# A change to a kernel

A Trainium2 kernel in raw Bass. Each change is traced through the code before it is run; then its result is given, and at the end why.

## The inputs

From the reference program:

~~~python
kernel_name = 'mk_adaln_d1_jaxref_r4_33bfbf'
_drawn_inputs = setup_inputs
def setup_inputs(seed: int=0):
    np.random.seed(seed)
    _w = jnp.asarray
    def _L0_attn_setup():
        import jax, jax.numpy as jnp
        import numpy as np
        EPS = 1.1920929e-07
        def _rms(x):
            return x * jax.lax.rsqrt(jnp.mean(x * x, axis=-1, keepdims=True) + EPS)
        key = jax.random.key(seed)
        k0, k1, k2, k3 = jax.random.split(key, 4)
        B, S, D, DFF = (4, 512, 512, 2048)
        x = jax.random.normal(k0, (B, S, D), dtype=jnp.float32)
        w_qkv = jax.random.normal(k1, (3 * D, D), dtype=jnp.float32) * 0.02
        w_swiglu = jax.random.normal(k2, (2 * DFF, D), dtype=jnp.float32) * 0.02
        w_out = jax.random.normal(k3, (D, DFF), dtype=jnp.float32) * 0.02
        return {'x': x, 'w_qkv': w_qkv, 'w_swiglu': w_swiglu, 'w_out': w_out}
    _L0_attn_in = _L0_attn_setup()
    def _L0_ffn_setup():
        import jax, jax.numpy as jnp
        import numpy as np
        K = 2
        def gelu(v):
            return jax.nn.gelu(v, approximate=False)
        key = jax.random.key(seed)
        ks = jax.random.split(key, 10)
        B, S, D, H, E = (4, 512, 512, 256, 8)
        SH = 2 * H
        u = lambda k_, shape, b: jax.random.uniform(k_, shape, jnp.float32, -b, b)
        return {'x': jax.random.normal(ks[0], (B, S, D), jnp.float32), 'gate_w': u(ks[1], (D, E), 1.0 / D), 'w1': u(ks[2], (E, D, H), 1.0 / D), 'b1': u(ks[3], (E, H), 1.0 / np.sqrt(D)), 'w2': u(ks[4], (E, H, D), 1.0 / H), 'b2': u(ks[5], (E, D), 1.0 / np.sqrt(H)), 'shared_w1': u(ks[6], (D, SH), 1.0 / D), 'shared_b1': u(ks[7], (SH,), 1.0 / np.sqrt(D)), 'shared_w2': u(ks[8], (SH, D), 1.0 / SH), 'shared_b2': u(ks[9], (D,), 1.0 / np.sqrt(SH))}
    _L0_ffn_in = _L0_ffn_setup()
    _L0_c = _w((lambda *s: np.random.randn(*s).astype(np.float32) * 0.05)(2, 512))
    _L0_wmod = _w((lambda *s: np.random.randn(*s).astype(np.float32) * 0.05)(512, 6 * 512) * 512 ** (-0.5))
    _d = {'L0_attn_x': _L0_attn_in['x'], 'L0_attn_w_qkv': _L0_attn_in['w_qkv'], 'L0_attn_w_swiglu': _L0_attn_in['w_swiglu'], 'L0_attn_w_out': _L0_attn_in['w_out'], 'L0_ffn_gate_w': _L0_ffn_in['gate_w'], 'L0_ffn_w1': _L0_ffn_in['w1'], 'L0_ffn_b1': _L0_ffn_in['b1'], 'L0_ffn_w2': _L0_ffn_in['w2'], 'L0_ffn_b2': _L0_ffn_in['b2'], 'L0_ffn_shared_w1': _L0_ffn_in['shared_w1'], 'L0_ffn_shared_b1': _L0_ffn_in['shared_b1'], 'L0_ffn_shared_w2': _L0_ffn_in['shared_w2'], 'L0_ffn_shared_b2': _L0_ffn_in['shared_b2'], 'L0_c': _L0_c, 'L0_wmod': _L0_wmod}
    _x0 = _d['L0_attn_x']
    _d['L0_attn_x'] = jax.random.normal(jax.random.fold_in(jax.random.key(seed), 1), (2, 2048, 512), dtype=_x0.dtype)
    del _x0
    return _d
def setup_inputs(seed=0):
    import zlib
    import numpy as np
    out = dict(_drawn_inputs(seed))
    spreads = {}
    factors = {'L0_attn_w_qkv': 8.0,
     'L0_attn_w_swiglu': 8.0,
     'L0_attn_w_out': 8.0,
     'L0_ffn_gate_w': 170.887,
     'L0_ffn_w1': 200.0,
     'L0_ffn_b1': 200.0,
     'L0_ffn_w2': 187.852,
     'L0_ffn_b2': 200.0,
     'L0_ffn_shared_w1': 200.0,
     'L0_ffn_shared_b1': 200.0,
     'L0_ffn_shared_w2': 200.0,
     'L0_ffn_shared_b2': 200.0}
    for name, (base, spread) in spreads.items():
        noise = np.random.default_rng([zlib.crc32(name.encode()), seed]).standard_normal(out[name].shape)
        drawn = base * np.exp(spread * noise) if base else spread * noise
        out[name] = jnp.asarray(drawn.astype(out[name].dtype))
    for name, factor in factors.items():
        out[name] = (out[name] * factor).astype(out[name].dtype)
    return out
~~~

## The kernel

This version passes the check below. Parts that the changes do not touch are left out, as marked.

~~~python
from collections import namedtuple
from contextlib import ExitStack
import math
import concourse.bass as bass
from concourse import mybir
F32 = mybir.dt.float32
F32R = mybir.dt.float32r
I32 = mybir.dt.int32
U32 = mybir.dt.uint32
ALU = mybir.AluOpType
ACT = mybir.ActivationFunctionType
AX_X = mybir.AxisListType.X
P = 128
# ... lines 14 to 27 left out
def build(nc, x, x_tok, c, wmod, w_qkv, w_swi, w_sh, w_exp, b1s, b1r, b2r, b2s, gate_w, ident, tri, rank, tokid, ebase,
          thr, jota, list0, zrows, out):
    NT = x.shape[0]
    D = x.shape[2] // TT * P
# ... lines 32 to 34 left out
    E = gate_w.shape[1] // NC
    N = NT * TT
# ... lines 37 to 47 left out
    NSLOT = (2 * N + E * (P - 1)) // P
    REGION = N
    EXP_W = 4 * MOE_W
    LIST_ROWS = list0.shape[0]
    assert NC == 4 and NB_SEQ == 2 and NB == 8 and NB_S == 4 and E == 8 and HC == 2 and NSUB == 4
    assert LIST_ROWS >= E * REGION + (NSLOT - E) * P + P
    def place(j):
        return (j + 5) % NB
    QKV0, B0, C0, S0, R0 = 0, 4, 12, 20, 24
    R_ORDER = (2, 3, 4, 5, 0, 1, 6, 7)
    y_dram = nc.dram_tensor("y_scratch", (NT, P, CHW), F32, kind="Internal").ap()
    r1_dram = nc.dram_tensor("residual_1", (N, D), F32, kind="Internal").ap()
    x1_dram = nc.dram_tensor("residual_2", (N, D), F32, kind="Internal").ap()
    h_dram = nc.dram_tensor("h_rows", (N + P, 2 * D), F32, kind="Internal").ap()
    list_dram = nc.dram_tensor("slot_list", (LIST_ROWS, 2), U32, kind="Internal").ap()
    mod_dram = nc.dram_tensor("mod_rows", (6, NB_SEQ, D), F32, kind="Internal").ap()
    ctx = ExitStack()
    with ctx:
        def at(name, kb, shape, dt=F32):
            return nc.alloc_sbuf_tensor_at(name, shape, dt, offset=BASE + int(kb * KB))
        def sem(name):
            return ctx.enter_context(nc.semaphore(name))
        def sems(suffix, names):
            return namedtuple("Sems", names)(*[sem(f"{n}_{suffix}") for n in names.split()])
        w_blk = at("w_blk", 32, [P, NB, 2, SWI_W], F32R)
        w_shr = at("w_shr", 96, [P, NB_S, 2, MOE_W], F32R)
        w_rt = at("w_rt", 0, [P, E, EXP_W], F32R)
        k_t, q_t, kv_t, wc_t = [at(n, 8 * i, [P, CHW]) for i, n in enumerate(("k_t", "q_t", "kv_t", "wc_t"))]
        hT = at("hT", 0, [P, CHW])
        hrow = at("hrow", 8, [P, NSUB, 2 * D])
        cb1, sbb, gbb, gb_t = [at(n, 24 + 2 * i, [P, D]) for i, n in enumerate(("cb1", "sbb", "gbb", "gb_t"))]
        tab_g = at("tab_g", 0, [P, NSLOT, E])
        tab_h = at("tab_h", 3, [P, NSLOT, E])
        raw = [at(f"raw{i}", 128 + 6 * i, [P, SWI_W]) for i in range(2)]
        x_t = at("x_t", 140, [P, CHW])
        x_hi = at("x_hi", 148, [P, CHW], F32R)
        x_lo = at("x_lo", 156, [P, CHW], F32R)
        x_a = at("x_a", 164, [P, CHW])
        sq_t = at("sq_t", 172, [P, CHW])
        wv_t = at("wv_t", 180, [P, CHW])
        sum_x, sum_qk, rs_x, nt_x, rs_qk = [at(n, 188 + 2 * i, [P, TT])
                                           for i, n in enumerate(("sum_x", "sum_qk", "rs_x", "nt_x", "rs_qk"))]
        nt_qk = sum_qk
        r_t = at("r_t", 164, [P, NSUB, D])
        act_t = at("act_t", 172, [P, 2, TT])
        s_t = at("s_t", 176, [P, 2, TT])
        s_hi = at("s_hi", 180, [P, 3, TT], F32R)
        s_lo = at("s_lo", 186, [P, 3, TT], F32R)
        ga_t = [at(f"ga_t{q}", 192 + 2 * q, [P, D]) for q in range(NB_SEQ)]
        a1_t = at("a1_t", 196, [P, D])
        b1_t = at("b1_t", 198, [P, D])
        tmp = [at(f"tmp{i}", 200 + 2 * i, [P, D]) for i in range(2)]
# ... lines 100 to 106 stand in the diff
        xT_lo = at("xT_lo", 184, [P, 2, D], F32R)
        gT_hi = at("gT_hi", 188, [P, 2, H], F32R)
        gT_lo = at("gT_lo", 190, [P, 2, H], F32R)
        o_t = [at(f"o_t{i}", 164 + 2 * i, [P, D]) for i in range(3)]
        small = [204 * KB]
        def sm(name, shape, dt=F32):
            n = 4
            for s in shape[1:]:
                n *= s
            t = nc.alloc_sbuf_tensor_at(name, shape, dt, offset=BASE + small[0])
# ... lines 117 to 125 stand in the diff
        c_e = sm("c_e", [P, NC * NB_SEQ])
        id2 = sm("id2", [NB_SEQ, NB_SEQ])
        carry_kv = sm("carry_kv", [P, NC])
        carry_w = sm("carry_w", [P, NC])
        eps_t = sm("eps_t", [P, 3])
        eps_ln, eps_rms, seed_shift = eps_t[:, 0:1], eps_t[:, 1:2], eps_t[:, 2:3]
        gw_t = sm("gw_t", [P, NC * E])
        b1s_t = sm("b1s_t", [P, NB_S])
        rank_t = sm("rank_t", [P, E])
        tokid_t = sm("tokid_t", [P, NT * NSUB])
        ebase_t = sm("ebase_t", [P, E])
        stat = sm("stat", [P, NSUB, 6])
        mv = sm("mv", [P, NSUB, 2])
        var_t = sm("var_t", [P, NSUB])
        half_t = sm("half_t", [P, NSUB], I32)
        rstd = sm("rstd", [P, NSUB])
        sqv = sm("sqv", [P, NSUB])
        prev = sm("prev", [P, NSUB, E])
        lg, eq, top1, lg2, top2, mask, slot_f = [
            at(n, 198 + i / 8, [P, NSUB, E]) for i, n in enumerate(("lg", "eq", "top1", "lg2", "top2", "mask", "slot_f"))]
        m1, m2, fst, th = [sm(n, [P, NSUB]) for n in ("m1", "m2", "fst", "th")]
# ... lines 147 to 153 stand in the diff
        thr_t = at("thr_t", 6, [P, N // P])
        jota_t = at("jota_t", 6.25, [P, NSLOT])
        tab_c = at("tab_c", 6.75, [P, E, N // P])
        tab_f = at("tab_f", 24, [P, 3, NSLOT])
        tab = sm("tab", [P, 2, NSLOT], I32)
        bank = [ctx.enter_context(nc.psum_tensor(f"bank{i}", [P, TT], F32)) for i in range(8)]
        b_qk, b_x = bank[6], bank[7]
        const_in, c_in, id2_in = sem("const_in"), sem("c_in"), sem("id2_in")
        wmod_in = [sem(f"wmod_in{v}") for v in range(6)]
        raw_in = [sem("raw_in0"), sem("raw_in1")]
        raw_sw = [sem("raw_sw0"), sem("raw_sw1")]
        w_hi_ok, w_ok = sem("w_hi_ok"), sem("w_ok")
        ones_ok, carry_ok, keep_ok = sem("ones_ok"), sem("carry_ok"), sem("keep_ok")
        c_exp, c_silu = sem("c_exp"), sem("c_silu")
        mod_mm, mod_row, mod_tr, mod_cp, mod_ok = [sem(n) for n in ("mod_mm", "mod_row", "mod_tr", "mod_cp", "mod_ok")]
        mod_st, setup_v = sem("mod_st"), sem("setup_v")
        xa_in, x_in, r_in = sem("xa_in"), sem("x_in"), sem("r_in")
        r_st, x1_st, out_st = sem("r_st"), sem("x1_st"), sem("out_st")
        xh_ok, xl_ok = sem("xh_ok"), sem("xl_ok")
        y_st, hT_st, pad_st = sem("y_st"), sem("hT_st"), sem("pad_st")
        hr_st = [sem(f"hr_st{g}") for g in range(NSUB)]
        LN = "sum0 mean_mm d_ok dsq_ok sum1 var_mm seed_ok rstd_ok dr_ok h_ok"
        na = sems("norm_a", LN + " hsq_ok sum2 rms_mm rrms_ok n_ok seedr_ok")
        a = sems("qkv", "mm x_used kq_ev ksum k_mm seed_k rk_ok kn_ok w_ok qsum q_mm seed_q rq_ok qn_ok e_ok wv_ok "
                        "scan_ok carry den_ok seed_y y0_ok y_ok")
        act_chain, pool_chain, dve_chain = sem("act_chain"), sem("pool_chain"), sem("dve_chain")
        ffn = {p: sems(p, "up act_ok s_ok sh_ok sl_ok dn ev_ok") for p in "bcs"}
        bc_in, r0_ok = sem("bc_in"), sem("r0_ok")
        n2 = sems("norm_2", "h_ok x1_ok tr_ok hT_ok logit_mm rows_ok lt_mm d_ok th_ok mask_ok rk_mm pos_ok "
# ... lines 183 to 190 stand in the diff
        def ch(t, m):
            return t[:, m * TT:(m + 1) * TT]
        def rows(t):
            return t[:, :].rearrange("p (c n) -> p c n", c=NC)
        def over_chunks(t):
            return t[:, :].rearrange("p (o n) -> p o n", o=1).broadcast_to([P, NC, TT])
        def vec(t, v, m):
            return mod_t[:, t, v * NC + m:v * NC + m + 1]
        CA, SA = 0, 1
        halves = [slice(0, CHW // 2), slice(CHW // 2, CHW)]
        wmod_bufs = [k_t, q_t, wv_t, kv_t, wc_t, k_t]
        def tokens(dram, t):
            return dram[t * TT:(t + 1) * TT, :].rearrange("(g p) d -> p g d", p=P)
        def piece_of(i):
            if i < B0:
                return w_qkv[i], w_blk[:, 1 + i, 0, :], w_blk[:, 1 + i, 1, :], SWI_W
            if i < S0:
                j = i - B0
                p = place(j % NB)
                return w_swi[j], w_blk[:, p, 0, :], w_blk[:, p, 1, :], SWI_W
            if i < R0:
                j = i - S0
                return w_sh[j], w_shr[:, j, 0, :], w_shr[:, j, 1, :], MOE_W
            e, part = R_ORDER[(i - R0) // 2], (i - R0) % 2
            n = H if part == 0 else D
# ... lines 216 to 221 stand in the diff
            def piece(i):
                if i >= 2:
                    sp.wait_ge(w_ok, i - 1)
                src, _, _, n = piece_of(i)
                sp.dma_start(raw[i % 2][:, 0:n], src).then_inc(raw_in[i % 2], 16)
            def load_xa(t):
                sp.dma_start(x_a[:, :], x[t]).then_inc(xa_in, 16)
            def load_wmod(k):
                sp.dma_start(wmod_bufs[k][:, :], wmod[MOD_ORDER[k]]).then_inc(wmod_in[k], 16)
            def store_mod(k):
                sp.wait_ge(mod_row, k + 1)
                sp.dma_start(mod_dram[MOD_ORDER[k]], wmod_bufs[k][0:NB_SEQ, 0:D]).then_inc(mod_st, 16)
            sp.dma_start(c_t[:, :], c).then_inc(c_in, 16)
            load_xa(0)
            sp.dma_start(id2[:, :], ident[0:NB_SEQ, 0:NB_SEQ]).then_inc(id2_in, 16)
            for k in range(2):
                load_wmod(k)
            piece(0)
            piece(1)
            for k in (2, 3, 4):
                load_wmod(k)
            store_mod(0)
            sp.wait_ge(mod_tr, 1)
            sp.wait_ge(mod_st, 16)
            load_wmod(5)
            piece(2)
            sp.wait_ge(na.dr_ok, NC)
            load_xa(1)
            piece(3)
            for k in range(1, 6):
                store_mod(k)
            piece(4)
            piece(5)
            sp.dma_start(list_dram, list0).then_inc(pad_st, 16)
            sp.dma_start(h_dram[N:N + P, :], zrows).then_inc(pad_st, 16)
            for dst, src in ((ident_t, ident), (tri_t, tri), (gw_t, gate_w), (b1s_t, b1s), (rank_t, rank),
                             (tokid_t, tokid), (ebase_t, ebase)):
                sp.dma_start(dst[:, :], src).then_inc(const_in, 16)
            for t in range(NT):
                u = t + 1
                if u + 1 < NT:
                    sp.wait_ge(na.dr_ok, NC * (u + 1))
# ... lines 264 to 310 left out
            def second_norm_out(u):
                for g in range(NSUB):
                    sp.wait_ge(n2.h_ok, NSUB * u + g + 1)
                    at_row = u * TT + g * P
                    sp.dma_start(h_dram[at_row:at_row + P, :], hrow[:, g, :]).then_inc(hr_st[g], 16)
# ... lines 316 to 322 left out
            def load_gain(q):
                sp.dma_start(gbs_t[:, :], mod_dram[V_GB, q:q + 1, :].broadcast_to([P, D])).then_inc(gs_in, 16)
            def hT_out(u):
                sp.wait_ge(n2.hT_ok, NSUB * (u + 1))
                sp.dma_start(y_dram[u], hT[:, :]).then_inc(hT_st, 16)
            for q in range(NB_SEQ):
                if q == 0:
                    sp.wait_ge(y_st, 16 * NT)
                for t in range(T_SEQ * q, T_SEQ * (q + 1)):
                    if t >= 1:
                        second_norm_out(t - 1)
                    if t == T_SEQ * q:
                        load_bcast(cb1, V_CB, q)
                        load_bcast(sbb, V_SB, q)
                        load_bcast(gb_t, V_GB, q)
                        sp.dma_start(gbb[:, :], b2s.broadcast_to([P, D])).then_inc(bc_in, 16)
                    if t >= 1:
                        hT_out(t - 1)
                    nxt = ("c", t + 2) if t + 2 < NT else ("s", t + 2 - NT)
                    next_x(*nxt)
            second_norm_out(LAST)
            sp.wait_ge(ffn["c"].s_ok, NB * NT)
            load_gain(0)
            hT_out(LAST)
            sp.wait_ge(hT_st, 16 * NT)
            sp.wait_ge(n2.logit_mm, NT)
            sp.dma_start(thr_t[:, :], thr).then_inc(tb_in, 16)
            sp.dma_start(jota_t[:, :], jota).then_inc(tb_in, 16)
            for t in range(NT):
                if t + 2 < NT:
                    next_x("s", t + 2)
                if t == LAST:
                    sp.wait_ge(ffn["s"].up, NB_S * NT)
                    sp.dma_start(b2r_t[:, :], b2r).then_inc(b2r_in, 16)
                sp.wait_ge(ffn["s"].ev_ok, NSUB * (t + 1))
                sp.dma_start(tokens(out, t), r_t[:, :, :]).then_inc(out_st, 16)
                sp.wait_ge(out_st, 16 * (t + 1))
                if t < LAST:
                    load_r(x1_dram, t + 1)
                if t == T_SEQ - 1:
                    load_gain(1)
                    sp.wait_ge(ffn["c"].ev_ok, NSUB * NT)
                    sp.wait_ge(n2.cnt_mm, 1)
# ... lines 366 to 378 stand in the diff
        @block.gpsimd
        def _(pool):
            def split_piece(i):
                _, hi, lo, n = piece_of(i)
                if i < SP_PIECES:
                    pool.wait_ge(raw_in[i % 2], 16 * (i // 2 + 1))
                else:
                    pool.wait_ge(raw_sw[i % 2], 16 * ((i - SP_PIECES) // 2 + 1))
                src = raw[i % 2][:, 0:n]
                if i >= R0:
                    src = src.rearrange("p (m n) -> p m n", n=hi.shape[2])
                nc.gpsimd.tensor_scalar(hi, src, 1.0, 1.0, ALU.mult, ALU.mult).then_inc(w_hi_ok, 1)
                pool.wait_ge(w_hi_ok, i + 1)
                nc.gpsimd.tensor_tensor(lo, src, hi.bitcast(F32), ALU.subtract).then_inc(w_ok, 1)
            def fetch(i):
                pool.wait_ge(w_ok, i - 1)
                src, _, _, n = piece_of(i)
                pool.dma_start(raw[i % 2][:, 0:n], src).then_inc(raw_sw[i % 2], 16)
            n_chain = [0]
            def chunk_sum(dst, src, ready, before, done):
                for m in range(1, NC):
                    if ready is not None:
                        pool.wait_ge(ready, before + m + 1)
                    ins = nc.gpsimd.tensor_tensor(dst[:, :], ch(src, 0) if m == 1 else dst[:, :], ch(src, m), ALU.add)
                    if m < NC - 1:
                        n_chain[0] += 1
                        ins.then_inc(pool_chain, 1)
                        pool.wait_ge(pool_chain, n_chain[0])
                    else:
                        ins.then_inc(done, 1)
            def sum_x0(u):
                pool.wait_ge(xa_in, 16 * (u + 1))
                chunk_sum(sum_x, x_a, None, 0, na.sum0)
            def sum_d(u):
                chunk_sum(sum_x, sq_t, na.dsq_ok, NC * u, na.sum1)
            def sum_h(u):
                chunk_sum(sum_x, sq_t, na.hsq_ok, NC * u, na.sum2)
            for i in range(3):
                split_piece(i)
            pool.wait_ge(na.rms_mm, 1)
            sum_x0(1)
            split_piece(3)
            sum_d(1)
# ... lines 422 to 449 left out
                    split_piece(5)
            split_piece(6)
            fetch(8)
            split_piece(7)
            fetch(9)
            pool.wait_ge(a.x_used, NC * NT)
            for i in range(8, C0):
                split_piece(i)
                fetch(i + 2)
            for j in range(NB):
                pool.wait_ge(ffn["b"].dn, NB * LAST + j + 1)
                split_piece(C0 + j)
                fetch(C0 + j + 2)
            def to_lists(u):
                pool.wait_ge(n2.pos_ok, u + 1)
                if u == 0:
                    pool.wait_ge(pad_st, 32)
                for s in range(NSUB):
                    for k in range(2):
                        pool.indirect_dma_start(
                            list_dram, bass.IndirectOffsetOnAxis(ap=pos[:, 2 * s + k:2 * s + k + 1], axis=0),
                            pay[:, s, k, :].bitcast(U32), None).then_inc(lst_st, 16)
            for u in range(LAST - 1):
                to_lists(u)
            for j, freed in enumerate((0, 1, 2, 2)):
                pool.wait_ge(ffn["c"].dn, NB * LAST + freed + 1)
                split_piece(S0 + j)
                fetch(S0 + j + 2)
            for i in range(R0, R0 + 4):
                pool.wait_ge(ffn["c"].dn, NB * LAST + (5 if i < R0 + 2 else 6))
                split_piece(i)
                fetch(i + 2)
            to_lists(LAST - 1)
            for i in range(R0 + 4, R0 + 8):
                pool.wait_ge(ffn["c"].dn, NB * NT)
                split_piece(i)
                fetch(i + 2)
            to_lists(LAST)
            pool.wait_ge(n2.tab_ok, 1)
            for g in range(NSUB):
                pool.wait_ge(hr_st[g], 16 * NT)
            for i in range(R0 + 8, R0 + 12):
# ... lines 492 to 504 stand in the diff
                    pool.wait_ge(sc_st, 16 * j)
# ... lines 506 to 512 stand in the diff
                pool.wait_ge(hr_st[g], 16 * NT)
            pool.wait_ge(pad_st, 32)
            gather(0)
            gather(1)
            for j in range(4):
                pool.wait_ge(ffn["s"].dn, NB_S * LAST + 2 + 2 * (j // 2))
                split_piece(R0 + 12 + j)
                if j < 2:
# ... lines 521 to 530 stand in the diff
                nc.tensor.matmul(dst, w[:, 0, col:col + P], rhs_hi, start=start, stop=False)
                nc.tensor.matmul(dst, w[:, 0, col:col + P], rhs_lo, start=False, stop=False)
                return nc.tensor.matmul(dst, w[:, 1, col:col + P], rhs_hi, start=False, stop=stop)
            def by_tokens(dst, lhs_hi, lhs_lo, w, col, start, stop):
                nc.tensor.matmul(dst, lhs_hi, w[:, 0, col:col + D], start=start, stop=False)
                nc.tensor.matmul(dst, lhs_hi, w[:, 1, col:col + D], start=False, stop=False)
                return nc.tensor.matmul(dst, lhs_lo, w[:, 0, col:col + D], start=False, stop=stop)
            def from_x(dst, w, col, first_of_tile=None):
                for m in range(NC):
                    if first_of_tile is not None:
                        pe.wait_ge(xl_ok, first_of_tile + m + 1)
                    ins = product(dst, w, ch(x_hi, m), ch(x_lo, m), col + m * P, m == 0, m == NC - 1)
                return ins
            def mean(dst, src):
                return nc.tensor.matmul(dst[:, :], mean_w[:, :], src[:, :], start=True, stop=True)
            def modulate(v):
                pe.wait_ge(wmod_in[v], 16)
                for k in range(NC):
                    ins = nc.tensor.matmul(bank[v % 5][0:NB_SEQ, :], c_t[:, k * NB_SEQ:(k + 1) * NB_SEQ],
                                           wmod_bufs[v][:, k * D:(k + 1) * D], start=(k == 0), stop=(k == NC - 1))
                ins.then_inc(mod_mm, 1)
            def rows_to_columns(v):
                pe.wait_ge(mod_row, v + 1)
                for m in range(NC):
                    at_ = (v * NC + m) * NB_SEQ
                    ins = nc.tensor.transpose(b_qk[:, at_:at_ + NB_SEQ], wmod_bufs[v][0:NB_SEQ, m * P:(m + 1) * P],
                                              id2[:, :])
                ins.then_inc(mod_tr, 1)
            def norm_mean(u):
                pe.wait_ge(na.sum0, u)
                mean(b_x, sum_x).then_inc(na.mean_mm, 1)
            def norm_var(u):
                pe.wait_ge(na.sum1, u)
                mean(b_x, sum_x).then_inc(na.var_mm, 1)
            def norm_rms(u):
                pe.wait_ge(na.sum2, u)
                mean(b_x, sum_x).then_inc(na.rms_mm, 1)
            def mean_of_chunks(dst, src, ready=None):
                for m in range(NC):
                    if ready is not None:
                        pe.wait_ge(ready, m + 1)
                    ins = nc.tensor.matmul(dst[:, :], mean_w[:, :], ch(src, m), start=(m == 0), stop=(m == NC - 1))
                return ins
# ... lines 574 to 596 left out
            for t in range(NT):
                u = t + 1
                first, stage1, stage2 = t == 0, u + 1 < NT, u < NT
                for o in range(NQKV - 3):
                    if first and o % 3 == 0:
                        pe.wait_ge(w_ok, o // 3 + 1)
# ... lines 603 to 616 left out
                pe.wait_ge(w_ok, NC)
# ... lines 618 to 632 left out
            def up2(p, t, s):
                f = ffn[p]
                w = w_blk[:, place(s), :, :]
                if t == 0:
                    pe.wait_ge(w_ok, (B0 if p == "b" else C0) + s + 1)
# ... lines 638 to 644 left out
            def up1(t, s):
                f = ffn["s"]
                if t == 0:
                    pe.wait_ge(w_ok, S0 + s + 1)
# ... lines 649 to 665 left out
            def rows_to_hT(u, g):
# ... lines 667 to 671 left out
                ins.then_inc(n2.tr_ok, 1)
# ... lines 673 to 684 left out
            def ranks_of(u):
                pe.wait_ge(n2.mask_ok, u + 1)
                nc.tensor.matmul(b_x[:, 0:NSUB * E], tri_t[:, :], mask[:, :, :], start=True, stop=False)
# ... lines 688 to 697 left out
                for t in range(NT):
                    for s in range(NB + 2):
                        if s < NB:
                            up2(p, t, s)
                        if s >= 2:
                            down(p, t, s - 2, w_blk[:, place(s - 2), :, :], 2 * QKV_W, NB)
                        if p == "c":
                            if t >= 2 and s == 0:
                                logits_to_tokens(t - 2)
                            if t >= 2 and s == 2:
                                ranks_of(t - 2)
                            if t >= 1 and 3 <= s < 7:
                                if s == 3 and t >= 2:
                                    pe.wait_ge(n2.pos_ok, t - 1)
                                rows_to_hT(t - 1, s - 3)
                            if t >= 1 and s == 7:
                                logits(t - 1)
            pe.wait_ge(ffn["c"].s_ok, NB * NT)
            for t in range(NT):
                for s in range(NB_S + 2):
                    if s < NB_S:
                        up1(t, s)
                    if s >= 2:
                        down("s", t, s - 2, w_shr[:, s - 2, :, :], QKV_W, NB_S)
                    if (t, s) == (0, 0):
                        logits_to_tokens(LAST - 1)
                    if (t, s) == (0, 2):
                        ranks_of(LAST - 1)
                    if (t, s) in ((0, 4), (0, 5), (1, 1), (1, 2)):
                        g = ((0, 4), (0, 5), (1, 1), (1, 2)).index((t, s))
                        if g == 0:
                            pe.wait_ge(n2.pos_ok, LAST)
                        rows_to_hT(LAST, g)
                    if (t, s) == (1, 4):
                        logits(LAST)
                    if (t, s) == (2, 0):
                        logits_to_tokens(LAST)
                    if (t, s) == (2, 3):
                        ranks_of(LAST)
                    if (t, s) == (3, 1):
                        pe.wait_ge(n2.pos_ok, NT)
                        nc.tensor.matmul(b_x[:, 0:E], mean_w[:, :], prev[:, 0, :], start=True,
# ... lines 740 to 750 stand in the diff
                if j in (0, 1, 2, 6, 7):
                    pe.wait_ge(w_ok, {0: R0 + 10, 1: R0 + 12, 2: R0 + 12, 6: R0 + 14, 7: R0 + 16}[j])
                pe.wait_ge(rt.xl_ok, j + 1)
                if j >= 2:
                    pe.wait_ge(rt.u_ok, j - 1)
                for m in range(NC):
                    tok = slice(m * P, (m + 1) * P)
                    at_ = e * EXP_W + m * 2 * H
                    nc.tensor.matmul(bank_u[j % 2][:, 0:2 * H], xT_hi[:, j % 2, tok], w_flat[:, bass.ds(at_, 2 * H)],
                                     start=(m == 0), stop=False)
                    ins = nc.tensor.matmul(bank_u[j % 2][:, 0:H], xT_lo[:, j % 2, tok], w_flat[:, bass.ds(at_, H)],
                                           start=False, stop=(m == NC - 1))
                ins.then_inc(rt.up, 1)
            def slot_turn(j):
                pe.wait_ge(rt.gl_ok, j + 1)
                if j >= 2:
                    pe.wait_ge(rt.gl_lo, j - 1)
                for m in range(HC):
                    ins = nc.tensor.transpose(bank_g[j % 2][:, m * P:(m + 1) * P], gl_t[:, j % 2, m * P:(m + 1) * P],
                                              ident_t[:, :])
                ins.then_inc(rt.gt_ok, 1)
            def slot_down(j, e):
                pe.wait_ge(rt.gl_lo, j + 1)
                if j >= 2:
                    pe.wait_ge(rt.o1_ok, j - 1)
                for m in range(HC):
                    tok = slice(m * P, (m + 1) * P)
                    hi = w_flat[:, bass.ds(e * EXP_W + 2 * MOE_W + m * 2 * D, D)]
                    lo = w_flat[:, bass.ds(e * EXP_W + 2 * MOE_W + m * 2 * D + D, D)]
                    nc.tensor.matmul(bank_o[j % 2][:, :], gT_hi[:, j % 2, tok], hi, start=(m == 0), stop=False)
                    nc.tensor.matmul(bank_o[j % 2][:, :], gT_hi[:, j % 2, tok], lo, start=False, stop=False)
                    ins = nc.tensor.matmul(bank_o[j % 2][:, :], gT_lo[:, j % 2, tok], hi, start=False,
                                           stop=(m == HC - 1))
                ins.then_inc(rt.dn, 1)
            w_flat = w_rt[:, :, :].rearrange("p e n -> p (e n)")
            pe.wait_ge(n2.tab_ok, 1)
            pe.wait_ge(ffn["s"].ev_ok, NSUB * NT)
            pe.wait_ge(ffn["s"].act_ok, NB_S * NT)
            def expert(j):
                return pe.value_load(tab[0:1, 1, j:j + 1], min_val=0, max_val=E - 1)
            slot_rows(0)
            e_now = expert(0)
            slot_up(0, e_now)
            slot_rows(1)
            for j in range(NSLOT):
                if j + 2 < NSLOT:
                    slot_rows(j + 2)
                slot_turn(j)
                if j + 1 < NSLOT:
# ... lines 800 to 804 left out
        def _(act):
# ... lines 806 to 881 left out
            def exp_k(t):
                act.wait_ge(a.kn_ok, t + 1)
                nc.scalar.activation(k_t[:, :], k_t[:, :], ACT.Exp, scale=-0.5).then_inc(a.w_ok, 1)
# ... lines 885 to 938 left out
            def take_hT(u, g):
                act.wait_ge(n2.tr_ok, NSUB * u + g + 1)
# ... lines 941 to 992 left out
            bank_x, bank_g = bank[4:6], bank[2:4]
            def slot_x(j):
                act.wait_ge(rt.tr_ok, j + 1)
                if j >= 2:
                    act.wait_ge(rt.up, j - 1)
                nc.scalar.activation(xT_hi[:, j % 2, :], bank_x[j % 2][:, :], ACT.Copy).then_inc(rt.xh_ok, 1)
            slot_x(0)
            slot_x(1)
            for j in range(NSLOT):
                act.wait_ge(rt.u_ok, j + 1)
                if j >= 2:
                    act.wait_ge(rt.gt_ok, j - 1)
                nc.scalar.activation(gl_t[:, j % 2, :], u_t[:, j % 2, :], ACT.Gelu).then_inc(rt.gl_ok, 1)
                if j + 2 < NSLOT:
                    slot_x(j + 2)
                act.wait_ge(rt.gt_ok, j + 1)
                if j >= 2:
                    act.wait_ge(rt.dn, j - 1)
                nc.scalar.activation(gT_hi[:, j % 2, :], bank_g[j % 2][:, 0:H], ACT.Copy).then_inc(rt.gh_ok, 1)
        @block.vector
        def _(dve):
# ... lines 1014 to 1113 left out
            def tail_0(t):
                for k, half in enumerate(halves):
# ... lines 1116 to 1128 left out
            def k_times_v(t, m, stage2):
                if m == 0:
                    if stage2:
                        dve.wait_ge(a.qsum, t + 1)
                    dve.wait_ge(a.w_ok, t + 1)
# ... lines 1134 to 1239 left out
            def second_norm(u, g):
                if u > 0:
                    dve.wait_ge(hr_st[g], 16 * u)
                    dve.wait_ge(n2.tr_ok, NSUB * (u - 1) + g + 1)
# ... lines 1244 to 1254 left out
            def first_max(onehot, src, top):
                then(nc.vector.reduce_max(top[:, :], src[:, :, :], axis=AX_X))
                then(nc.vector.tensor_tensor(eq[:, :, :], src[:, :, :], wide(top), ALU.is_equal))
                then(nc.vector.tensor_tensor(eq[:, :, :], eq[:, :, :], ranks, ALU.mult))
                then(nc.vector.reduce_max(fst[:, :], eq[:, :, :], axis=AX_X))
# ... lines 1260 to 1276 left out
            def positions(u):
# ... lines 1278 to 1284 left out
                for k, onehot in enumerate((top1, top2)):
                    then(nc.vector.tensor_tensor(eq[:, :, :], onehot[:, :, :], slot_f[:, :, :], ALU.mult))
                    then(nc.vector.reduce_sum(pos_f[:, :, k], eq[:, :, :], axis=AX_X))
                    nc.vector.tensor_copy(pay[:, :, k, 0].bitcast(U32), ids)
# ... lines 1289 to 1304 left out
            tokens_row = jota_t[:, :].rearrange("p (j o) -> p j o", o=1).broadcast_to([P, NSLOT, E])
            def table():
# ... lines 1307 to 1311 left out
                then(nc.vector.reduce_sum(nt_e[:, :], tab_c[:, :, :], axis=AX_X))
                then(nc.vector.tensor_scalar(nt_e[:, :], nt_e[:, :], 1.0, None, ALU.max))
                then(nc.vector.tensor_tensor_scan(cum_e[:, :], nt_e[:, :], nt_e[:, :], 0.0, ALU.add, ALU.bypass))
                ends = cum_e[:, :].rearrange("p (o e) -> p o e", o=1).broadcast_to([P, NSLOT, E])
                sizes = nt_e[:, :].rearrange("p (o e) -> p o e", o=1).broadcast_to([P, NSLOT, E])
                then(nc.vector.tensor_tensor(tab_g[:, :, :], tokens_row, ends, ALU.is_ge))
                then(nc.vector.reduce_sum(tab_f[:, 0, :], tab_g[:, :, :], axis=AX_X))
                then(nc.vector.tensor_tensor(tab_h[:, :, :], tab_g[:, :, :], sizes, ALU.mult))
                then(nc.vector.reduce_sum(tab_f[:, 1, :], tab_h[:, :, :], axis=AX_X))
# ... lines 1321 to 1325 left out
                nc.vector.tensor_copy(tab[:, :, :], tab_f[:, 1:3, :]).then_inc(n2.tab_ok, 1)
# ... lines 1327 to 1368 left out
                    if (t, s) == (0, 0):
                        gating(LAST - 1)
                        token_stats()
                        second_norm(LAST, 0)
                    if (t, s) == (0, 1):
                        second_norm(LAST, 1)
                        second_norm(LAST, 2)
                    if (t, s) == (0, 2):
                        second_norm(LAST, 3)
                    if (t, s) == (0, 3):
                        positions(LAST - 1)
                    if (t, s) == (2, 0):
                        gating(LAST)
                    if (t, s) == (2, 3):
                        positions(LAST)
                        then(nc.vector.tensor_tensor(prev[:, 0, :], prev[:, 3, :], mask[:, 3, :], ALU.add))
                    if (t, s) == (3, 1):
                        table()
                if t < LAST:
                    split(NC * (NT * PASS["s"] + t + 1))
                evacuate_s(t)
            bank_x, bank_u, bank_g, bank_o = bank[4:6], bank[6:8], bank[2:4], bank[0:2]
            def slot_x(j):
                dve.wait_ge(rt.xh_ok, j + 1)
                nc.vector.tensor_tensor(xT_lo[:, j % 2, :], bank_x[j % 2][:, :], xT_hi[:, j % 2, :].bitcast(F32),
                                        ALU.subtract).then_inc(rt.xl_ok, 1)
            def slot_u(j, e):
                dve.wait_ge(rt.up, j + 1)
                if j >= 2:
                    dve.wait_ge(rt.gl_ok, j - 1)
                u = u_t[:, j % 2, :]
                nc.vector.tensor_tensor(u, bank_u[j % 2][:, 0:H], b1r_t[:, bass.ds(e * H, H)],
                                        ALU.add).then_inc(rt.u1_ok, 1)
                dve.wait_ge(rt.u1_ok, j + 1)
                nc.vector.tensor_tensor(u, u, bank_u[j % 2][:, H:2 * H], ALU.add).then_inc(rt.u_ok, 1)
            def slot_g(j):
                dve.wait_ge(rt.gh_ok, j + 1)
                nc.vector.tensor_tensor(gT_lo[:, j % 2, :], bank_g[j % 2][:, 0:H], gT_hi[:, j % 2, :].bitcast(F32),
                                        ALU.subtract).then_inc(rt.gl_lo, 1)
            def slot_o(j, e):
                dve.wait_ge(rt.dn, j + 1)
                if j >= 3:
                    dve.wait_ge(sc_st, 16 * (j - 2))
# ... lines 1412 to 1419 stand in the diff
            dve.wait_ge(b1r_in, 16)
            slot_x(0)
            e_now = expert(0)
            slot_u(0, e_now)
            slot_x(1)
            dve.wait_ge(b2r_in, 16)
            dve.wait_ge(out_st, 16 * NT)
            for j in range(NSLOT):
                if j + 2 < NSLOT:
                    slot_x(j + 2)
                slot_g(j)
                if j + 1 < NSLOT:
                    e_next = expert(j + 1)
                    slot_u(j + 1, e_next)
                slot_o(j, e_now)
                e_now = e_next
def kernel(**inputs):
    import concourse.bacc as bacc
    import numpy as np
    from concourse.bass_utils import run_bass_kernel_spmd
    x = np.ascontiguousarray(inputs["L0_attn_x"])
    B, S, D = x.shape
    nc_, nt, n = D // P, B * S // TT, B * S
    E, _, H = inputs["L0_ffn_w1"].shape
    def blocks(w, rows_, cols):
        return np.asarray(w).reshape(rows_ // P, P, cols // P, P).transpose(2, 0, 1, 3)
    def wide(v):
        return np.tile(np.asarray(v).reshape(1, -1), (P, 1))
    w_qkv = blocks(np.asarray(inputs["L0_attn_w_qkv"]).T, D, 3 * D)
    w_qkv = np.concatenate([w_qkv[nc_:2 * nc_], w_qkv[0:nc_], w_qkv[2 * nc_:]])
    w_qkv = w_qkv.reshape(nc_, 3 * nc_, P, P).transpose(0, 2, 1, 3).reshape(nc_, P, 3 * nc_ * P)
    swi = np.asarray(inputs["L0_attn_w_swiglu"])
    F = swi.shape[0] // 2
    up = blocks(swi.T, D, 2 * F).transpose(0, 2, 1, 3).reshape(2, F // P, P, D)
    down = np.asarray(inputs["L0_attn_w_out"]).T.reshape(F // P, P, D)
    w_swi = np.concatenate([up[1], up[0], down], axis=2)
    sh = blocks(inputs["L0_ffn_shared_w1"], D, D).transpose(0, 2, 1, 3).reshape(nc_, P, D)
    w_sh = np.concatenate([sh, np.asarray(inputs["L0_ffn_shared_w2"]).reshape(nc_, P, D)], axis=2)
    w1 = np.asarray(inputs["L0_ffn_w1"]).reshape(E, nc_, P, H).transpose(0, 2, 1, 3).reshape(E, P, nc_ * H)
    w2 = np.asarray(inputs["L0_ffn_w2"]).reshape(E, H // P, P, D).transpose(0, 2, 1, 3).reshape(E, P, H // P * D)
    c = np.asarray(inputs["L0_c"]).reshape(B, nc_, P).transpose(2, 1, 0).reshape(P, nc_ * B)
    wmod = np.asarray(inputs["L0_wmod"]).reshape(nc_, P, 6, D).transpose(2, 1, 0, 3).reshape(6, P, nc_ * D)
    gate_w = np.asarray(inputs["L0_ffn_gate_w"]).reshape(nc_, P, E).transpose(1, 0, 2).reshape(P, nc_ * E)
# ... lines 1463 to 1466 left out
    arrays = {
        "x": x.reshape(nt, TT, nc_, P).transpose(0, 3, 2, 1).reshape(nt, P, nc_ * TT),
        "x_tok": x.reshape(n, D),
        "c": c, "wmod": wmod, "w_qkv": w_qkv, "w_swi": w_swi, "w_sh": w_sh, "w_exp": np.stack([w1, w2], axis=1),
# ... lines 1471 to 1491 left out
~~~

## The check

Each version is built for the chip and then run in the instruction-level simulator with its race detector on. The run must end, and the outputs must be finite and agree with the reference within bounds. A version can fail by a data race, a semaphore race, a deadlock, NaN or inf, wrong values, a read of memory that it has not written, or a refusal by the build. The simulator fills memory that was never written with NaN and refuses most reads of bytes that still belong to an earlier tile.

## Change 1, to the kernel above

~~~diff
--- before.py
+++ after.py
@@ -100,7 +100,8 @@
         b1r_t = at("b1r_t", 192, [P, E * H])
         gbs_t = at("gbs_t", 172, [P, D])
         b2r_t = at("b2r_t", 140, [P, E * D])
-        rows_t = [at("rows_t0", 156, [P, 2 * D]), at("rows_t1", 160, [P, 2 * D]), at("rows_t2", 200, [P, 2 * D])]
+        rows_t = [at(f"rows_t{i}", k, [P, 2 * D]) for i, k in enumerate((156, 160, 200, 128, 132, 136))]
+        NR = len(rows_t)
         u_t = at("u_t", 172, [P, 2, H])
         gl_t = at("gl_t", 174, [P, 2, H])
         xT_hi = at("xT_hi", 180, [P, 2, D], F32R)
@@ -117,9 +118,10 @@
             small[0] += (n + 31) // 32 * 32
             assert small[0] <= SIZE
             return t
+        lst = at("lst", 204, [P, NSLOT, 2], U32)
         mean_w = sm("mean_w", [P, P])
+        tri_t = sm("tri_t", [P, P])
         ident_t = sm("ident_t", [P, P])
-        tri_t = sm("tri_t", [P, P])
         mod_t = sm("mod_t", [P, NT, 2 * NC + 2])
         mod_raw = sm("mod_raw", [P, 2 * NC * NB_SEQ])
         c_t = sm("c_t", [P, NC * NB_SEQ])
@@ -147,7 +149,6 @@
         pos_f = sm("pos_f", [P, NSUB, 2])
         pos = sm("pos", [P, NSUB * 2], U32)
         pay = sm("pay", [P, NSUB, 2, 2])
-        lst = sm("lst", [P, 4, 2], U32)
         lg_rows = at("lg_rows", 196, [E, TT])
         nt_e = sm("nt_e", [P, E])
         cum_e = sm("cum_e", [P, E])
@@ -183,8 +184,8 @@
                          "cnt_mm tab_ok")
         lst_st = sem("lst_st")
         b1r_in, b2r_in, tb_in, gs_in = sem("b1r_in"), sem("b2r_in"), sem("tb_in"), sem("gs_in")
-        ls_in = [sem(f"ls_in{i}") for i in range(4)]
-        rw_in = [sem(f"rw_in{i}") for i in range(3)]
+        ls_in = [sem(f"ls_in{i}") for i in range(3)]
+        rw_in = [sem(f"rw_in{i}") for i in range(6)]
         sc_st = sem("sc_st")
         rt = sems("routed", "tr_ok xh_ok xl_ok up u1_ok u_ok gl_ok gt_ok gh_ok gl_lo dn o1_ok o_ok")
         PASS = {"a": 0, "b": 1, "c": 2, "s": 3}
@@ -216,6 +217,9 @@
             both = w_rt[:, e, part * 2 * MOE_W:(part + 1) * 2 * MOE_W].rearrange("p (m k n) -> p m k n", k=2, n=n)
             return w_exp[e, part], both[:, :, 0, :], both[:, :, 1, :], MOE_W
         SP_PIECES = 8
+        GROUPS = (0, 4, 16, NSLOT)
+        def group_of(j):
+            return 0 if j < GROUPS[1] else 1 if j < GROUPS[2] else 2
         block = ctx.enter_context(nc.Block())
         @block.sync
         def _(sp):
@@ -366,13 +370,9 @@
                     sp.dma_start(b1r_t[:, :], b1r).then_inc(b1r_in, 16)
                     sp.wait_ge(lst_st, 16 * 2 * NSUB * NT)
                     sp.wait_ge(n2.tab_ok, 1)
-                    for j in range(4):
+                    for j in range(NSLOT):
                         row = sp.value_load(tab[0:1, 0, j:j + 1], min_val=0, max_val=LIST_ROWS - P)
-                        sp.dma_start(lst[:, j, :], list_dram[bass.ds(row, P), :]).then_inc(ls_in[j], 16)
-            for j in range(4, NSLOT):
-                sp.wait_ge(sc_st, 16 * (j - 3))
-                row = sp.value_load(tab[0:1, 0, j:j + 1], min_val=0, max_val=LIST_ROWS - P)
-                sp.dma_start(lst[:, j % 4, :], list_dram[bass.ds(row, P), :]).then_inc(ls_in[j % 4], 16)
+                        sp.dma_start(lst[:, j, :], list_dram[bass.ds(row, P), :]).then_inc(ls_in[group_of(j)], 16)
             for s, n in ((y_st, 16 * NT), (hT_st, 16 * NT), (x1_st, 16 * NT), (r_st, 16 * NT), (out_st, 16 * NT),
                          (sc_st, 16 * NSLOT)):
                 sp.wait_ge(s, n)
@@ -492,13 +492,14 @@
                 split_piece(i)
                 fetch(i + 2)
             def gather(j):
-                pool.wait_ge(ls_in[j % 4], 16 * (j // 4 + 1))
-                if j >= 3:
-                    pool.wait_ge(rt.tr_ok, j - 2)
-                    pool.wait_ge(rt.o_ok, j - 2)
+                k = group_of(j)
+                pool.wait_ge(ls_in[k], 16 * (GROUPS[k + 1] - GROUPS[k]))
+                if j >= NR:
+                    pool.wait_ge(rt.tr_ok, j - NR + 1)
+                    pool.wait_ge(rt.o_ok, j - NR + 1)
                 pool.indirect_dma_start(
-                    rows_t[j % 3][:, :], None, h_dram,
-                    bass.IndirectOffsetOnAxis(ap=lst[:, j % 4, 0:1], axis=0)).then_inc(rw_in[j % 3], 16)
+                    rows_t[j % NR][:, :], None, h_dram,
+                    bass.IndirectOffsetOnAxis(ap=lst[:, j, 0:1], axis=0)).then_inc(rw_in[j % NR], 16)
             def scatter(j):
                 pool.wait_ge(rt.o_ok, j + 1)
                 if j >= 1:
@@ -506,7 +507,7 @@
                 else:
                     pool.wait_ge(out_st, 16 * NT)
                 pool.indirect_dma_start(
-                    out, bass.IndirectOffsetOnAxis(ap=lst[:, j % 4, 0:1], axis=0), o_t[j % 3][:, :], None,
+                    out, bass.IndirectOffsetOnAxis(ap=lst[:, j, 0:1], axis=0), o_t[j % 3][:, :], None,
                     compute_op=ALU.add).then_inc(sc_st, 16)
             pool.wait_ge(ffn["s"].up, NB_S * NT)
             for g in range(NSUB):
@@ -521,10 +522,13 @@
                     fetch(R0 + 14 + j)
             pool.wait_ge(ffn["s"].ev_ok, NSUB * NT)
             gather(2)
+            pool.wait_ge(w_ok, R0 + 2 * E)
+            for j in range(3, NR):
+                gather(j)
             for j in range(NSLOT):
                 scatter(j)
-                if j + 3 < NSLOT:
-                    gather(j + 3)
+                if j + NR < NSLOT:
+                    gather(j + NR)
         @block.tensor
         def _(pe):
             def product(dst, w, rhs_hi, rhs_lo, col, start, stop):
@@ -740,11 +744,11 @@
                                          stop=True).then_inc(n2.cnt_mm, 1)
             bank_x, bank_u, bank_g, bank_o = bank[4:6], bank[6:8], bank[2:4], bank[0:2]
             def slot_rows(j):
-                pe.wait_ge(rw_in[j % 3], 16 * (j // 3 + 1))
+                pe.wait_ge(rw_in[j % NR], 16 * (j // NR + 1))
                 if j >= 2:
                     pe.wait_ge(rt.xl_ok, j - 1)
                 for m in range(NC):
-                    ins = nc.tensor.transpose(bank_x[j % 2][:, m * P:(m + 1) * P], rows_t[j % 3][:, m * P:(m + 1) * P],
+                    ins = nc.tensor.transpose(bank_x[j % 2][:, m * P:(m + 1) * P], rows_t[j % NR][:, m * P:(m + 1) * P],
                                               ident_t[:, :])
                 ins.then_inc(rt.tr_ok, 1)
             def slot_up(j, e):
@@ -1412,8 +1416,8 @@
                 o = o_t[j % 3][:, :]
                 nc.vector.tensor_tensor(o, bank_o[j % 2][:, :], b2r_t[:, bass.ds(e * D, D)], ALU.add).then_inc(rt.o1_ok, 1)
                 dve.wait_ge(rt.o1_ok, j + 1)
-                nc.vector.scalar_tensor_tensor(out=o, in0=o, scalar=lst[:, j % 4, 1:2].bitcast(F32),
-                                               in1=rows_t[j % 3][:, D:2 * D], op0=ALU.mult,
+                nc.vector.scalar_tensor_tensor(out=o, in0=o, scalar=lst[:, j, 1:2].bitcast(F32),
+                                               in1=rows_t[j % NR][:, D:2 * D], op0=ALU.mult,
                                                op1=ALU.mult).then_inc(rt.o_ok, 1)
             def expert(j):
                 return dve.value_load(tab[0:1, 1, j:j + 1], min_val=0, max_val=E - 1)
~~~

### Trace

1. The hunks, in order.
 - `rows_t` grows from 3 to 6 tiles, at 156, 160, 200, 128, 132 and 136 KB; `NR = 6`.
 - `lst` becomes `[P, NSLOT, 2]` at 204 KB; `tri_t` moves ahead of `ident_t`.
 - The old small `lst` of 4 entries goes.
 - `ls_in` shrinks from 4 to 3 semaphores; `rw_in` grows from 3 to 6.
 - `GROUPS` and `group_of` are added.
 - SP issues all list loads in one loop at `t == T_SEQ - 1`; the later loop with its `sc_st` waits goes.
 - `gather` and `scatter` index `lst` by `j` and rows by `j % NR`; the reuse waits become `j - NR + 1`.
 - Pool gains `wait_ge(w_ok, R0 + 2 * E)`, gathers 3 to 5, and a lookahead of 6.
 - PE `slot_rows` and DVE `slot_o` take the new indices.

2. Constants. N = 4096, NT = 8, E = 8, so NSLOT = (8192 + 1016) // 128 = 71. `lst` takes 71 * 8 = 568 bytes per partition. `small` also starts at 204 KB and `at` does not advance it. So `mean_w` covers bytes 0 to 511 of that area, `tri_t` 512 to 1023, and `ident_t` 1024 to 1535. `lst` lies over all of `mean_w` and the first 56 bytes of `tri_t`, and stops 456 bytes short of `ident_t`.

3. Is `mean_w` or `tri_t` still needed when `lst` is written? SP reaches the loads after `sp.wait_ge(n2.cnt_mm, 1)`. That increment sits on the PE matmul at (3, 1), `nc.tensor.matmul(b_x[:, 0:E], mean_w[:, :], prev[:, 0, :]...)`. The last `tri_t` reader is `ranks_of(LAST)` at (2, 3), earlier on PE. The Trainium skill's TensorE page says matmuls start and complete in program order, so `cnt_mm >= 1` covers both reads. The norm means and `mean_of_chunks` belong to earlier passes. The printed routed code on PE reads `ident_t`, `rows_t`, `xT`, `gT`, `gl_t`, `w_flat` and `tab` only. Their initial writers are far earlier: PE has consumed both tables by then. Part of `down` is left out; its arguments name only weights. The overlay closes on `cnt_mm`.

4. Is `ident_t` safe? It is read by every `slot_rows` and `slot_turn`, through slot 70. Its first byte is at 1024 and `lst` ends at 568. Without the swap of `tri_t` it would begin at 512 and be overwritten; the swap removes that.

5. Do the new row tiles collide? Each is 2 * 512 * 4 = 4 KB. `rows_t3` to `rows_t5` cover 128 to 140 KB. `w_rt` holds 8 * 4096 * 4 bytes = 128 KB, ending at 128. `w_shr` and `w_blk` end at 128 as well. `b2r_t` covers 140 to 156. The tenants of 128 to 140 are `raw0` and `raw1`, the weight staging buffers.

6. When are the `raw` buffers free? Pieces number R0 + 2 * E = 24 + 16 = 40. `split_piece(39)` is j = 3 of `split_piece(R0 + 12 + j)`, and its final subtraction raises `w_ok` to 40. The last fetches are R0 + 14 and R0 + 15, at j < 2; each has to land before its split through `raw_sw`. Gathers 3, 4 and 5 follow `pool.wait_ge(w_ok, R0 + 2 * E)`, which waits for that subtraction to complete on all eight cores. Piece 38 used `raw0`: its subtraction precedes piece 39's on every core, and the skill's GPSIMD page has each core taking its instructions in order. No staging read or DMA write remains. Closed. Gathers 0 to 2 keep tiles 156, 160 and 200 and their former positions and waits.

7. List semaphores. Group 0 is slots 0 to 3, group 1 is 4 to 15, group 2 is 16 to 70. Their totals are 4 * 16 = 64, 12 * 16 = 192 and 55 * 16 = 880. Could a shared semaphore let a wait pass early? The skill's DMA page warns that two DMAs in flight on one semaphore can fill each other's count. Here every wait is for the group's full total: `16 * (GROUPS[k + 1] - GROUPS[k])`. Nothing else increments these semaphores, so the value is met only when every load in the group has landed. Closed.

8. Are the list data and the table ready for 71 loads? SP first waits `lst_st >= 16 * 2 * 4 * 8 = 1024`, all 64 list scatters, and `tab_ok >= 1`. `to_lists(0)` waited for `pad_st >= 32`, so `list0` is in place. All 71 loads come after both waits. The removed `sc_st` waits protected reuse of four `lst` slots; each slot now has its own 8 bytes, written once, so nothing needs them.

9. Does the early loop block SP? Within it only `value_load` and DMA issue occur. The waits before it are the former ones, and Pool reaches `to_lists(LAST)` before any `ls_in` wait. SP then goes on to tiles 4 to 7 and supplies `out_st`. No new cycle appears. The later `gather(2)` waits for the shared pass, which SP can still feed.

10. Gather reuse by hand. Gathers 0 to 5 have no reuse wait. After `scatter(0)`, `gather(6)` uses tile 0 and waits `tr_ok >= 1` and `o_ok >= 1`: slot 0's transposes and its DVE read of columns D to 2D. After `scatter(29)`, `gather(35)` uses tile 5 and waits for 30, slot 29's readers, which used tile 5. The last is `gather(70)` after `scatter(64)`: tile 4, wait 65, slot 64. Each matches the former occupant.

11. `rw_in` by hand. Slot 0 waits 16 on semaphore 0; slot 6 waits 32; slot 35 waits 16 * 6 = 96 on semaphore 5, its sixth gather; slot 70 waits 16 * 12 = 192 on semaphore 4, its twelfth (4, 10, ..., 70). The next gather on one semaphore is issued only after `tr_ok` shows that PE passed the earlier wait. Two gathers on one semaphore are never in flight together.

12. Could Pool starve the pipeline? `scatter(0)` now follows gathers 3 to 5, which wait on `w_ok` and `ls_in[1]` only. PE itself needs `w_ok` 40 no later than slot 7. `scatter(j)` needs `o_ok >= j + 1`, whose rows, through slot j + 2, are gathered already: at j = 0 rows 0 to 5 are issued. DVE's `slot_o` waits `sc_st >= 16 * (j - 2)`, met by scatters before j. No cycle.

13. DVE reads `lst[:, j, 1:2]` without its own `ls_in` wait. The chain is `ls_in`, `gather(j)`, `rw_in`, PE `tr_ok`, ACT `xh_ok`, DVE `xl_ok`, then `up` and `dn`, so the load is ordered. Both reads of the slot, offset and gain, use the same `j`. Operands start on partition 0 in SBUF, so quadrants agree.

14. Resources. `small` loses 32 bytes and no later area grows beyond it. Two semaphores are added net, leaving roughly 150 named, against the 256 on the core, of which some are reserved. The group-2 wait of 880 stays below the 1024 already used on `lst_st`.

15. Weighing. No fault was found. The riskiest access is the `lst` load over `mean_w` and `tri_t`, closed by `sp.wait_ge(n2.cnt_mm, 1)` together with the swap that keeps `ident_t` clear. Next is `gather(4)` over `raw1`, closed by `pool.wait_ge(w_ok, R0 + 2 * E)`. The version is expected to pass.

Verdict before the run: it passes the check (chance of passing: 90 in 100).

### Result

The version passed the check. It also gave the right result on a Trainium2 chip.

## Why change 1 passed

A near version failed with a data race:

~~~text
RaceCondition: Single-core race (core 0)
WRITE(rows_t4_95) without proper synchronization with prior op READ(raw1_65) which is Pool instruction #310, but this WRITE is only synchronized with Pool instructions through #309. The current op is SDMA packets on SWDGE queue 0 (qPoolDynamic) engines 0,1,2,3,4,5,6,7,8,9,10,11,12,13,14,15 (#100 on engine 0).
Prior Instruction I-2303 :  PL TensorTensor wait:S[w_hi_ok]>=40 out=[dt.float32r@w_rt_51_set+31232:[[32768, 128], [1024, 2], [1, 512]]] in=[dt.float32@raw1_65_set:[[1536, 128], [1, 1024]], dt.float32@w_rt_51_set+30720:[[32768, 128], [1024, 2], [1, 512]]] op=AluOpType.subtract  update:S[w_ok]++1
[cut]
~~~

From that version to this one:

~~~diff
--- before.py
+++ after.py
@@ -522,5 +522,7 @@
                     fetch(R0 + 14 + j)
             pool.wait_ge(ffn["s"].ev_ok, NSUB * NT)
-            for j in range(2, NR):
+            gather(2)
+            pool.wait_ge(w_ok, R0 + 2 * E)
+            for j in range(3, NR):
                 gather(j)
             for j in range(NSLOT):
~~~

The easiest place to break is the reuse of the weight staging buffers. `rows_t3` to `rows_t5` cover 128 to 140 KB, where `raw0` (128 to 134) and `raw1` (134 to 140) lie. The last reader of `raw1` is the subtraction in `split_piece(39)`, which raises `w_ok` to 40.

Pool issues both that subtraction and the gathers, but issue order does not complete it before a DMA writes. The Trainium skill's GPSIMD page says consecutive Pool instructions are no barrier between cores, and that completion releases only what waits on the semaphore. `pool.wait_ge(w_ok, R0 + 2 * E)`, which is 40, supplies the order.

The near version lacks only that line. Its message names WRITE(`rows_t4_95`) against READ(`raw1_65`) by Pool instruction #310, `I-2303`, with Pool known only through #309. `I-2303` carries `wait:S[w_hi_ok]>=40` and `update:S[w_ok]++1`, so it is piece 39's subtraction, and `rows_t4` (132 to 136) meets `raw1` at 134. The wait on `ffn["s"].ev_ok` did not cover it. `gather(2)` writes `rows_t2` at 200 KB, outside the staging area, so it can stay ahead of the wait.

The `lst` overlay holds by `sp.wait_ge(n2.cnt_mm, 1)`, and by `tri_t` standing ahead of `ident_t`.

The trace in hindsight. The forecast was right. Step 6 decided it: it named piece 39's subtraction, the prior instruction in the near version's message, and the wait for 40.

Step 12 is false in "gathers 3 to 5, which wait on `w_ok` and `ls_in[1]` only": `group_of(3)` is 0, so gather 3 waits for 64 on `ls_in[0]`, and only 4 and 5 wait on `ls_in[1]` for 192. The conclusion stands, since gathers 0 to 2 have already met `ls_in[0]`.

Step 6 is false in saying that gathers 0 to 2 keep their former waits. Each formerly waited for 16 on its own `ls_in[j]`, and each now waits for 64 on `ls_in[0]`, the total of slots 0 to 3. Their tiles and positions are unchanged, and the wait for the full total still covers their own loads.

Step 3 rests partly on left-out PE lines for later readers of `mean_w` and `tri_t`. The simulator pass settles that doubt for the checker, and the correct chip result agrees with it. The near version on a chip: not run.

To carry over. When new DMA destinations are laid over buffers that Pool compute reads, look for a wait that covers the completion of the last such read, or an explicit drain, before the first DMA into those bytes, even when Pool issues both. Work out from the byte ranges which destination overlaps which buffer.
